# A change to a kernel

A Trainium2 kernel in raw Bass. Each change is traced through the code before it is run; then its result is given, and at the end why.

## The inputs

The reference program's inputs, by name, type and shape:

~~~text
L0_attn_x: float32 [4, 1024, 256]
L0_attn_q_w: float32 [256, 256]
L0_attn_k_w: float32 [256, 256]
L0_attn_v_w: float32 [256, 256]
L0_attn_q_b: float32 [256]
L0_attn_k_b: float32 [256]
L0_attn_v_b: float32 [256]
L0_attn_out_w: float32 [256, 256]
L0_attn_out_b: float32 [256]
L0_ffn_ln1_w: float32 [256]
L0_ffn_ln2_w: float32 [256]
L0_ffn_Wq: float32 [256, 256]
L0_ffn_Wk: float32 [256, 256]
L0_ffn_Wv: float32 [256, 256]
L0_ffn_Wo: float32 [256, 256]
L0_ffn_A: float32 [256, 16]
L0_ffn_B: float32 [16, 1024]
L0_ffn_W_in_base: float32 [1024, 256]
L0_ffn_W_up_base: float32 [1024, 256]
L0_ffn_W_down: float32 [256, 1024]
~~~

## The kernel

This version passes the check below. Parts that the changes do not touch are left out, as marked.

~~~python
from contextlib import ExitStack
import numpy as np
import concourse.bass as bass
from concourse import mybir
F32 = mybir.dt.float32
BF16 = mybir.dt.bfloat16
ALU = mybir.AluOpType
ACT = mybir.ActivationFunctionType
AX = mybir.AxisListType
P = 128
B, S, D = 4, 1024, 256
H, HD = 16, 16
F = 1024
R = 16
KC = D // P
FC = F // P
CH = 512
CT = CH // P
HALVES = S // CH
GH = 4
GROUPS = B * H // GH
GD = GH * HD
NG = H // GH
ST = S // P
# ... lines 25 to 29 left out
AROWS = SROWS + 2
SETS = 3
SCALE = HD ** -0.5
AHEAD = 2
# ... lines 34 to 36 left out
class Program:
    def __init__(self, nc, ctx, a, out):
        self.nc, self.ctx, self.a, self.out = nc, ctx, a, out
    def sb(self, name, shape, dt=F32, ctx=None):
        return (ctx or self.ctx).enter_context(self.nc.sbuf_tensor(name, shape, dt))
    def ps(self, name, shape, ctx, dt=F32):
        return ctx.enter_context(self.nc.psum_tensor(name, shape, dt))
    def sem(self, name):
        return self.ctx.enter_context(self.nc.semaphore(name))
def build(nc, a, out):
    with ExitStack() as ctx:
        p = Program(nc, ctx, a, out)
        p.q_scr = [nc.dram_tensor(f"q_scr{n}", (PARTS, B * D, S), BF16, kind="Internal").ap() for n in range(2)]
        p.k_scr = [nc.dram_tensor(f"k_scr{n}", (PARTS, B * D, S), BF16, kind="Internal").ap() for n in range(2)]
        p.v_scr = [nc.dram_tensor(f"v_scr{n}", (GROUPS, S, GH * VW), F32, kind="Internal").ap() for n in range(2)]
        p.att_scr = [nc.dram_tensor(f"att_scr{n}", (GROUPS, S, GD), F32, kind="Internal").ap() for n in range(2)]
        p.u_scr = nc.dram_tensor("u_scr", (B * S, D), F32, kind="Internal").ap()
        p.zT_scr = nc.dram_tensor("zT_scr", (D, B * S), F32, kind="Internal").ap()
        p.ident = p.sb("ident", [P, P])
        p.ident_bf = p.sb("ident_bf", [P, P], BF16)
        p.causal = p.sb("causal", [P, 2, P], BF16)
        p.eps = p.sb("eps", [P, 2])
        p.x_all = p.sb("x_all", [P, B * ST, D])
# ... lines 60 to 62 left out
        attention(p, 0, causal=False)
        project_ffn(p)
        attention(p, 1, causal=True)
        feed_forward(p)
def constants(p):
    nc = p.nc
    zeroed, shaped = p.sem("const_zeroed"), p.sem("constants_shaped")
    with nc.Block() as block:
        @block.gpsimd
        def _(pool):
            nc.gpsimd.memset(p.ident[:], 0.0).then_inc(zeroed, 1)
            nc.gpsimd.memset(p.ident_bf[:], 0.0).then_inc(zeroed, 1)
            nc.gpsimd.memset(p.causal[:], 0.0).then_inc(zeroed, 1)
# ... lines 76 to 78 left out
            for m in (p.ident, p.ident_bf):
                nc.gpsimd.affine_select(out=m[:], in_=m[:], compare_op=ALU.not_equal, fill=1.0, base=0,
                                        pattern=[[-1, P]], channel_multiplier=1).then_inc(shaped, 1)
            for form, step in ((0, -1), (1, 1)):
                nc.gpsimd.affine_select(out=p.causal[:, form, :], in_=p.causal[:, form, :], compare_op=ALU.is_ge, fill=MASKED, base=0,
                                        pattern=[[step, P]], channel_multiplier=-step).then_inc(shaped, 1)
            pool.wait_ge(shaped, 4)
def wait_apart(p, eng, sem, value):
    eng.wait_ge(sem, value)
    eng.sem_inc(p.waits_apart, 1)
def rows_in(w):
    return w.rearrange("(k p) n -> p k n", p=P)
def store_v(sp, scr, b, h, vout, stored):
    for hg in range(NG):
        sp.dma_start(scr[bass.ds(b * NG + hg, 1), h * CH:(h + 1) * CH, :].rearrange("o (t p) c -> p (o t) c", p=P),
                     vout[:, :, hg * GH:(hg + 1) * GH, :].rearrange("p t h c -> p t (h c)")).then_inc(stored, 16)
def project_rope(p):
    nc, a = p.nc, p.a
    with ExitStack() as ctx:
        def sb(name, shape, dt=F32):
            return p.sb("r_" + name, shape, dt, ctx)
# ... lines 100 to 117 left out
        t_ps = p.ps("r_t_ps", [P, KC, CH], ctx)
        pair_ps = [p.ps(f"r_pair_ps{u}", [P, 2, CH], ctx) for u in range(2)]
        v_ps = p.ps("r_v_ps", [P, CT, D], ctx)
# ... lines 121 to 129 left out
        UB = UC * HALVES
        N_LOADS = 9
        def chunk(b, h):
            return b * HALVES + h
        def unit(b, h, u):
            return b * UB + (h * UC + u)
        with nc.Block() as block:
            @block.sync
            def _(sp):
                for b in range(B):
                    sp.dma_start(p.x_all[:, b * ST:(b + 1) * ST, :],
                                 a["x"][b * S:(b + 1) * S, :].rearrange("(t p) c -> p t c", p=P)).then_inc(x_in[b], 16)
                for u in range(2):
                    sp.sem_inc(parts_free[u], 16)
                    sp.sem_inc(vout_free[u], 16 * NG)
                with sp.Fori(0, B) as b:
                    for h in range(HALVES):
                        for u in range(UC):
                            m = u % KC
                            scr = (p.q_scr if u < KC else p.k_scr)[0]
                            wait_apart(p, sp, part_done[2], unit(b, h, u) + 1)
# ... lines 151 to 158 left out
            def _(pool):
                for h in range(2):
                    nc.gpsimd.memset(vout[h][:], 1.0).then_inc(v_ones, 1)
                pool.sem_inc(sum_done, AHEAD)
                with pool.Fori(0, B) as b:
                    for h in range(HALVES):
                        for u in range(UC):
                            k, n = u % 2, unit(b, h, u)
                            pool.wait_ge(cos_done, n + 1)
                            pool.wait_ge(sin_done, n + 1 + AHEAD)
# ... lines 169 to 174 left out
            def _(act):
# ... lines 176 to 179 left out
                def roots(b):
                    for h in range(HALVES):
                        act.wait_ge(mv_done, CT * (chunk(b, h) + 1))
                        nc.scalar.activation(sd[h][:], mv[h][:, :, 1], ACT.Sqrt, bias=p.eps[:, 0:1]).then_inc(sd_done, 1)
                def split(b, h):
                    act.wait_ge(t_done, chunk(b, h) + 1 + AHEAD)
                    nc.scalar.copy(xnT[h][:], t_ps[:]).then_inc(xnT_done, 1)
                    for u in range(UC):
                        k, n = u % 2, unit(b, h, u)
                        act.wait_ge(parts_free[k], 16 * (b * (UB // 2) + h * (UC // 2) + u // 2 + 1))
                        act.wait_ge(sum_done, n + 1 + AHEAD)
                        nc.scalar.copy(parts[k][:, 0, :], t_sum[k][:]).then_inc(part_done[0], 1)
                        act.wait_ge(rest_done, n + 1)
                        nc.scalar.copy(parts[k][:, 1, :], rest[k][:]).then_inc(part_done[1], 1)
                act.sem_inc(xnT_done, 1)
                roots(0)
                with act.Fori(0, B - 1) as b:
# ... lines 197 to 202 left out
            def _(dve):
# ... lines 204 to 212 left out
                    dve.wait_ge(sd_done, n + 1)
                    nc.vector.reciprocal(rstd[h][:], sd[h][:]).then_inc(rstd_done, 1)
                    dve.wait_ge(rstd_done, n + 1)
                    dve.wait_ge(t_done, n + 1)
                    for t in range(CT):
                        nc.vector.tensor_scalar(xn[h][:, t, :], p.x_all[:, bass.ds(n * CT + t, 1), :].rearrange("p o c -> p (o c)"),
                                                mv[h][:, t, 0:1], rstd[h][:, t:t + 1], ALU.subtract, ALU.mult).then_inc(xn_done, 1)
                def rope(b, h):
                    cols = slice(h * CH, (h + 1) * CH)
                    for u in range(UC):
                        k, n, m, j = u % 2, unit(b, h, u), u % KC, 2 * (u // KC)
                        dve.wait_ge(pair_done, n + 1)
                        dve.wait_ge(sum_done, n + 1)
                        nc.vector.scalar_tensor_tensor(t_cos[k][:], pair_ps[k][:, 0, :], bias[:, j, m:m + 1], cos[:, cols],
                                                       ALU.add, ALU.mult).then_inc(cos_done, 1)
                        nc.vector.scalar_tensor_tensor(t_sin[k][:], pair_ps[k][:, 1, :], bias[:, j + 1, m:m + 1], sin[:, cols],
                                                       ALU.add, ALU.mult).then_inc(sin_done, 1)
                    dve.wait_ge(v_done, chunk(b, h) + 1)
                    dve.wait_ge(vout_free[h], 16 * NG * (b + 1))
                    for t in range(CT):
                        nc.vector.tensor_tensor(vout[h][:, t, :, 0:HD], v_ps[:, t, :].rearrange("p (h c) -> p h c", c=HD),
                                                vbias[:].rearrange("p (h c) -> p h c", c=HD), ALU.add).then_inc(v_copied, 1)
                dve.sem_inc(sin_done, AHEAD)
                dve.sem_inc(v_copied, CT)
                dve.wait_ge(v_ones, 2)
                for b in range(B):
                    dve.wait_ge(x_in[b], 16)
                for h in range(HALVES):
                    norm(0, h)
                for h in range(HALVES):
                    normed(0, h)
                dve.wait_ge(w_in, 16 * N_LOADS)
                with dve.Fori(0, B - 1) as b:
                    rope(b, 0)
                    for h in range(HALVES):
                        norm(b + 1, h)
                    normed(b + 1, 0)
                    rope(b, 1)
                    normed(b + 1, 1)
                rope(B - 1, 0)
                rope(B - 1, 1)
            @block.tensor
            def _(pe):
                pe.sem_inc(t_done, AHEAD)
                pe.wait_ge(w_in, 16 * N_LOADS)
                def project(b, h):
                    n = chunk(b, h)
                    pe.wait_ge(xn_done, CT * (n + 1))
                    pe.wait_ge(xnT_done, n + 1)
                    for kc in range(KC):
                        for t in range(CT):
                            last = nc.tensor.transpose(t_ps[:, kc, t * P:(t + 1) * P], xn[h][:, t, kc * P:(kc + 1) * P], p.ident[:])
                    last.then_inc(t_done, 1)
                    pe.wait_ge(xnT_done, n + 2)
                    pe.wait_ge(v_copied, CT * (n + 1))
                    for t in range(CT):
                        for kc in range(KC):
                            last = nc.tensor.matmul(v_ps[:, t, :], xnT[h][:, kc, t * P:(t + 1) * P], w["v"][:, kc, :],
                                                    start=kc == 0, stop=kc == KC - 1)
                    last.then_inc(v_done, 1)
                    for u in range(UC):
                        m, names = u % KC, (("q", "qr") if u < KC else ("k", "kr"))
                        pe.wait_ge(sin_done, unit(b, h, u) + 1)
                        for j, name in enumerate(names):
                            for kc in range(KC):
                                last = nc.tensor.matmul(pair_ps[u % 2][:, j, :], w[name][:, kc, m * P:(m + 1) * P], xnT[h][:, kc, :],
                                                        start=kc == 0, stop=kc == KC - 1)
                        last.then_inc(pair_done, 1)
                with pe.Fori(0, B) as b:
                    project(b, 0)
                    project(b, 1)
def attention(p, layer, causal):
    nc = p.nc
    q_scr, k_scr, v_scr, att_scr = p.q_scr[layer], p.k_scr[layer], p.v_scr[layer], p.att_scr[layer]
    with ExitStack() as ctx:
        def sb(name, shape, dt=F32):
            return p.sb(f"a{layer}_" + name, shape, dt, ctx)
        def sem(name):
            return p.sem(f"a{layer}_" + name)
        qa = [sb(f"q{s}", [AROWS, GH, S], BF16) for s in range(SETS)]
        ka = [sb(f"k{s}", [AROWS, GH, S], BF16) for s in range(SETS)]
        va = [sb(f"v{s}", [P, ST, GH, VW]) for s in range(SETS)]
        probs = [sb(f"p{j}", [P, GH, S]) for j in range(2)]
        row_max = sb("rmax", [P, GH, ST])
        neg_max = sb("negmax", [GH * ST, 2, P], BF16)
        o_sb = sb("o", [P, S])
        rden = sb("rden", [P, ST * GH])
        o_out = sb("oout", [P, ST * GH, HD])
        ring = [p.ps(f"a{layer}_ring{j}", [P, S], ctx) for j in range(2)]
        s_ps = [p.ps(f"a{layer}_s{j}", [P, CH], ctx) for j in range(2)]
        o_ps = p.ps(f"a{layer}_o_ps", [P, S], ctx)
        loaded, ones_set = [sem(f"loaded{s}") for s in range(SETS)], sem("ones_set")
        ring_full, ring_free = sem("ring_full"), sem("ring_free")
        neg_hi_done, neg_in = sem("neg_hi_done"), sem("neg_in")
        s_full, exp_done, pv_done = sem("s_full"), sem("exp_done"), sem("pv_done")
        o_copied, rden_done, stored = sem("o_copied"), sem("rden_done"), sem("stored")
# ... lines 309 to 340 stand in the diff
            @block.sync
            def _(sp):
                def load(g, s):
                    rows = bass.ds(g * GD, GD)
                    for j in range(len(Q_PARTS)):
                        for t, scr, part in ((qa[s], q_scr, Q_PARTS[j]), (ka[s], k_scr, K_PARTS[j])):
                            sp.dma_start(t[j * HD:(j + 1) * HD, :, :],
                                         scr[part, rows, :].rearrange("(h d) t -> d h t", d=HD)).then_inc(loaded[s], 16)
                    sp.dma_start(va[s][:].rearrange("p t h c -> p t (h c)"),
                                 v_scr[bass.ds(g, 1), :, :].rearrange("o (t p) c -> p (o t) c", p=P)).then_inc(loaded[s], 16)
                def place_max(units_before, s):
                    wait_apart(p, sp, ring_free, units_before + 1 + AHEAD)
                    for j in range(2):
                        sp.dma_start(qa[s][SROWS + j:SROWS + j + 1, :, :].rearrange("o h (t q) -> o (h t) q", q=P),
                                     neg_max[:, j, :]).then_inc(neg_in, 16)
                def store(g, units_before):
# ... lines 357 to 368 stand in the diff
                    load(g, g)
# ... lines 370 to 379 stand in the diff
                for s in range(SETS):
# ... lines 381 to 414 stand in the diff
                def negate(g_of, number, ps):
                    dve.wait_ge(ring_full, number + 1)
                    dve.wait_ge(neg_in, 32 * (g_of + 1))
                    nc.vector.tensor_scalar(neg_max[:, 0, :], ps[0:GH * ST, 0:P], -1.0, None, ALU.mult).then_inc(neg_hi_done, 1)
                    dve.wait_ge(neg_hi_done, g_of + 1)
                    nc.vector.scalar_tensor_tensor(neg_max[:, 1, :], ps[0:GH * ST, 0:P], -1.0, neg_max[:, 0, :],
                                                   ALU.mult, ALU.subtract).then_inc(ring_free, 1)
                def divide(g, number, ps):
                    o_t = ps[:].rearrange("p (n c) -> p n c", c=VW)
                    dve.wait_ge(ring_full, number + 1)
                    dve.wait_ge(stored, 16 * (g + 1))
                    nc.vector.reciprocal(rden[:], o_t[:, :, HD]).then_inc(rden_done, 1)
# ... lines 427 to 444 stand in the diff
                negate(0, SCORES, slot(SCORES))
# ... lines 446 to 459 stand in the diff
                        hi = min(width, lo + CH)
                        diagonal = causal and hi == width
                        last = nc.tensor.matmul(ps[:, lo:hi], qa[s][0:SROWS, h, qt * P:(qt + 1) * P], ka[s][0:SROWS, h, lo:hi],
                                                start=True, stop=not diagonal)
# ... lines 464 to 474 stand in the diff
                    last.then_inc(ring_full, 1)
                def weigh(g, s, kt, c):
# ... lines 477 to 551 stand in the diff
                     scr[bass.ds(b * NG + hg, 1), h * CH:(h + 1) * CH, :].rearrange("o (t p) c -> p (o t) c", p=P)).then_inc(loaded, 16)
def tile_of(x, n):
    return x[:, bass.ds(n, 1), :].rearrange("p o c -> p (o c)")
def project_ffn(p):
    nc, a = p.nc, p.a
    with ExitStack() as ctx:
        def sb(name, shape, dt=F32):
            return p.sb("f_" + name, shape, dt, ctx)
        def sem(name):
            return p.sem("f_" + name)
        w = {n: sb(f"w_{n}", [P, KC, D]) for n in ("out", "q2", "k2", "v2")}
        ln1, obias = sb("ln1", [P, KC]), sb("obias", [P, D])
        att = [sb(f"att{h}", [P, CT, D]) for h in range(2)]
        attT = [sb(f"attT{h}", [P, KC, CH]) for h in range(2)]
        y = [sb(f"y{h}", [P, CT, D]) for h in range(2)]
        yn = [sb(f"yn{h}", [P, CT, D]) for h in range(2)]
        u = [sb(f"u{h}", [P, CT, D]) for h in range(2)]
        z = [sb(f"z{h}", [P, CT, D]) for h in range(2)]
        zT = [sb(f"zT{h}", [P, KC, CH]) for h in range(2)]
        square = sb("square", [P, CT, D])
        stats = [[sb(f"stats{j}{h}", [P, CT, 6]) for h in range(2)] for j in range(2)]
        mv = [[sb(f"mv{j}{h}", [P, CT, 2]) for h in range(2)] for j in range(2)]
        ssum = [sb(f"ssum{h}", [P, CT]) for h in range(2)]
        sd = [[sb(f"sd{j}{h}", [P, CT]) for h in range(2)] for j in range(3)]
        rstd = [[sb(f"rstd{j}{h}", [P, CT]) for h in range(2)] for j in range(3)]
        rest = [sb(f"rest{k}", [P, CH]) for k in range(2)]
        parts = [sb(f"parts{k}", [P, PARTS, CH], BF16) for k in range(2)]
        vout = [sb(f"v{h}", [P, CT, H, VW]) for h in range(2)]
        t_ps = p.ps("f_t_ps", [P, KC, CH], ctx)
        y_ps = p.ps("f_y_ps", [P, CT, D], ctx)
        v_ps = p.ps("f_v_ps", [P, CT, D], ctx)
        unit_ps = [p.ps(f"f_unit_ps{k}", [P, CH], ctx) for k in range(2)]
        w_in, w_scaled, v_ones = sem("w_in"), sem("w_scaled"), sem("v_ones")
        att_in = [sem(f"att_in{h}") for h in range(2)]
        t_done, tT_done = sem("t_done"), sem("tT_done")
        yps_done, y_done, yn_done, x1_done = sem("yps_done"), sem("y_done"), sem("yn_done"), sem("x1_done")
        stats_done, mv_done = [sem(f"stats_done{j}") for j in range(2)], [sem(f"mv_done{j}") for j in range(2)]
        sd_done, rstd_done = [sem(f"sd_done{j}") for j in range(3)], [sem(f"rstd_done{j}") for j in range(3)]
        u_done, square_done, z_done = sem("u_done"), sem("square_done"), sem("z_done")
        unit_done, rest_done = sem("unit_done"), sem("rest_done")
        part_done = [sem(f"part{n}_done") for n in range(PARTS)]
        v_done, v_copied = sem("v_done"), sem("v_copied")
        parts_free = [sem(f"parts_free{k}") for k in range(2)]
        vout_free = [sem(f"vout_free{h}") for h in range(2)]
        u_free = [sem(f"u_free{h}") for h in range(2)]
        zT_free = [sem(f"zT_free{h}") for h in range(2)]
        UC = 2 * KC
        UB = UC * HALVES
        N_LOADS = 6
        def chunk(b, h):
            return b * HALVES + h
        def unit(b, h, i):
            return b * UB + (h * UC + i)
        def fill(b, which, h):
            return b * 2 * HALVES + (which * HALVES + h)
        with nc.Block() as block:
            @block.sync
            def _(sp):
                def load(b, h):
                    wait_apart(p, sp, t_done, fill(b, 0, h) + 1)
                    load_attention(sp, p.att_scr[0], b, h, att[h], att_in[h])
                def stores(b, h):
                    n = chunk(b, h)
                    wait_apart(p, sp, u_done, CT * (n + 1))
                    sp.dma_start(p.u_scr[bass.ds(n * CH, CH), :].rearrange("(t p) c -> p t c", p=P), u[h][:]).then_inc(u_free[h], 16)
                    wait_apart(p, sp, tT_done, fill(b, 1, h) + 2)
                    sp.dma_start(p.zT_scr[:, bass.ds(n * CH, CH)].rearrange("(k p) t -> p k t", p=P), zT[h][:]).then_inc(zT_free[h], 16)
                    for i in range(UC):
                        m = i % KC
                        scr = (p.q_scr if i < KC else p.k_scr)[1]
                        wait_apart(p, sp, part_done[2], unit(b, h, i) + 1)
                        sp.dma_start(scr[:, bass.ds(b * D + m * P, P), h * CH:(h + 1) * CH].rearrange("a r t -> r a t"),
                                     parts[i % 2][:]).then_inc(parts_free[i % 2], 16)
                    wait_apart(p, sp, v_copied, CT * (n + 2))
                    store_v(sp, p.v_scr[1], b, h, vout[h], vout_free[h])
                for h in range(2):
                    sp.sem_inc(parts_free[h], 16)
                    sp.sem_inc(u_free[h], 16)
                    sp.sem_inc(zT_free[h], 16)
                    sp.sem_inc(vout_free[h], 16 * NG)
                load(0, 0)
                load(0, 1)
                with sp.Fori(0, B - 1) as b:
# ... lines 635 to 646 left out
            def _(pool):
                for h in range(2):
                    nc.gpsimd.memset(vout[h][:], 1.0).then_inc(v_ones, 1)
                with pool.Fori(0, B) as b:
                    for h in range(HALVES):
# ... lines 652 to 655 left out
                    for h in range(HALVES):
                        for i in range(UC):
                            pool.wait_ge(part_done[1], unit(b, h, i) + 1)
                            nc.gpsimd.tensor_tensor(parts[i % 2][:, 2, :], rest[i % 2][:], parts[i % 2][:, 1, :], ALU.subtract).then_inc(part_done[2], 1)
            @block.scalar
            def _(act):
# ... lines 662 to 665 left out
                act.sem_inc(tT_done, 1)
# ... lines 667 to 669 left out
                with act.Fori(0, B) as b:
                    for h in range(HALVES):
                        act.wait_ge(t_done, fill(b, 0, h) + 1 + 2 * HALVES)
                        nc.scalar.copy(attT[h][:], t_ps[:]).then_inc(tT_done, 1)
                    for j in range(2):
                        for h in range(HALVES):
                            root(b, h, j)
                    for h in range(HALVES):
# ... lines 678 to 685 left out
                    for h in range(HALVES):
                        act.wait_ge(zT_free[h], 16 * (b + 1))
                        act.wait_ge(t_done, fill(b, 1, h) + 1 + 2 * HALVES)
                        nc.scalar.copy(zT[h][:], t_ps[:]).then_inc(tT_done, 1)
                        for i in range(UC):
                            k, n = i % 2, unit(b, h, i)
                            act.wait_ge(parts_free[k], 16 * (b * (UB // 2) + h * (UC // 2) + i // 2 + 1))
                            act.wait_ge(unit_done, n + 1)
                            nc.scalar.copy(parts[k][:, 0, :], unit_ps[k][:]).then_inc(part_done[0], 1)
                            act.wait_ge(rest_done, n + 1 + AHEAD)
                            nc.scalar.copy(parts[k][:, 1, :], rest[k][:]).then_inc(part_done[1], 1)
            @block.vector
            def _(dve):
# ... lines 699 to 711 left out
                dve.sem_inc(v_copied, CT)
                dve.sem_inc(y_done, CT)
                dve.sem_inc(rest_done, AHEAD)
# ... lines 715 to 719 left out
                with dve.Fori(0, B) as b:
                    for h in range(HALVES):
# ... lines 722 to 725 left out
                    for h in range(HALVES):
# ... lines 727 to 729 left out
                    for h in range(HALVES):
# ... lines 731 to 734 left out
                    for h in range(HALVES):
                        moments(b, h, 1, lambda tile, t: tile_of(p.x_all, tile), x1_done)
                    for h in range(HALVES):
# ... lines 738 to 742 left out
                    for h in range(HALVES):
# ... lines 744 to 746 left out
                    for h in range(HALVES):
# ... lines 748 to 751 left out
                        for i in range(UC):
                            k, n = i % 2, unit(b, h, i)
# ... lines 754 to 756 left out
            def _(pe):
                def turn(b, which, h, src, ready):
                    pe.wait_ge(ready, 16 * NG * (b + 1) if which == 0 else CT * (chunk(b, h) + 1))
                    pe.wait_ge(tT_done, fill(b, which, h) + 1)
                    for kc in range(KC):
                        for t in range(CT):
                            last = nc.tensor.transpose(t_ps[:, kc, t * P:(t + 1) * P], src[:, t, kc * P:(kc + 1) * P], p.ident[:])
                    last.then_inc(t_done, 1)
                    pe.wait_ge(tT_done, fill(b, which, h) + 2)
                def by_tokens(ps, srcT, weight, done):
                    for t in range(CT):
                        for kc in range(KC):
                            last = nc.tensor.matmul(ps[:, t, :], srcT[:, kc, t * P:(t + 1) * P], weight[:, kc, :],
                                                    start=kc == 0, stop=kc == KC - 1)
                    last.then_inc(done, 1)
                pe.sem_inc(t_done, 2 * HALVES)
                pe.wait_ge(w_in, 16 * N_LOADS)
                pe.wait_ge(w_scaled, 3 * KC)
                with pe.Fori(0, B) as b:
                    for h in range(HALVES):
# ... lines 777 to 779 left out
                    for h in range(HALVES):
# ... lines 781 to 783 left out
                        for i in range(UC):
                            m, name = i % KC, ("q2" if i < KC else "k2")
                            pe.wait_ge(rest_done, unit(b, h, i) + 1)
# ... lines 787 to 790 left out
def feed_forward(p):
    nc, a = p.nc, p.a
    with ExitStack() as ctx:
        def sb(name, shape, dt=F32):
            return p.sb("g_" + name, shape, dt, ctx)
# ... lines 796 to 816 left out
        t_ps = p.ps("g_t_ps", [P, KC, CH], ctx)
        gate_ps = [p.ps(f"g_gate_ps{j}", [P, CH], ctx) for j in range(2)]
        up_ps = [p.ps(f"g_up_ps{j}", [P, CH], ctx) for j in range(2)]
        down_ps = p.ps("g_down_ps", [P, CT, D], ctx)
# ... lines 821 to 829 left out
        def chunk(b, h):
            return b * HALVES + h
        with nc.Block() as block:
            @block.sync
            def _(sp):
# ... lines 835 to 840 left out
                def store(b, h):
                    n = chunk(b, h)
                    wait_apart(p, sp, result_done, CT * (n + 2))
                    sp.dma_start(p.out[bass.ds(n * CH, CH), :].rearrange("(t p) c -> p t c", p=P), result[h][:]).then_inc(result_free[h], 16)
                for h in range(2):
                    sp.sem_inc(result_free[h], 16)
                load(0, 0)
                load(0, 1)
                with sp.Fori(0, B - 1) as b:
                    for h in range(HALVES):
                        store(b, h)
                        load(b + 1, h)
                store(B - 1, 0)
                store(B - 1, 1)
# ... lines 855 to 857 left out
            def _(pool):
                nc.gpsimd.memset(a_pad[:], 0.0).then_inc(zeroed, 1)
                nc.gpsimd.memset(b_pad[:], 0.0).then_inc(zeroed, 1)
                pool.sem_inc(result_done, CT)
                with pool.Fori(0, B) as b:
                    for h in range(HALVES):
# ... lines 864 to 869 left out
            def _(act):
# ... lines 871 to 877 left out
                nc.scalar.copy(woa[:], t_ps[:, :, 0:P]).then_inc(woa_done, 1)
                def low_rank(b, h):
                    n = chunk(b, h)
                    act.wait_ge(t_done, n + 1)
                    nc.scalar.copy(attT[:], t_ps[:]).then_inc(attT_done, 1)
# ... lines 883 to 894 left out
                with act.Fori(0, B) as b:
# ... lines 896 to 902 left out
            def _(dve):
                dve.sem_inc(modh_done, 1)
                dve.sem_inc(hidden_done, AHEAD)
                dve.sem_inc(m_done, CT)
                dve.sem_inc(mn_done, 2 * CT)
# ... lines 908 to 939 left out
                with dve.Fori(0, B) as b:
# ... lines 941 to 947 left out
            def _(pe):
                def low_rank(b, h):
# ... lines 950 to 952 left out
                    for kc in range(KC):
                        for t in range(CT):
                            last = nc.tensor.transpose(t_ps[:, kc, t * P:(t + 1) * P], att[h][:, t, kc * P:(kc + 1) * P], p.ident[:])
                    last.then_inc(t_done, 1)
                    pe.wait_ge(attT_done, n + 1)
                    for j, (weight, src) in enumerate(((woa, attT), (a_ln, zT[h]))):
# ... lines 959 to 972 left out
                def down(b, h):
                    n = chunk(b, h)
                    pe.wait_ge(hidden_done, FC * (n + 1) + AHEAD)
# ... lines 976 to 989 left out
                with pe.Fori(0, B) as b:
# ... lines 991 to 996 left out
def constant_arrays():
# ... lines 998 to 1001 left out
    sign = np.where(np.arange(P) % HD < half, np.float32(-1), np.float32(1))[:, None]
# ... lines 1003 to 1006 left out
def kernel(**inputs):
# ... lines 1008 to 1031 left out
    for name, value in data.items():
        value = np.ascontiguousarray(value)
        arrays["in_" + name] = value
        args[name] = nc.dram_tensor("in_" + name, value.shape, mybir.dt.from_np(value.dtype), kind="ExternalInput").ap()
    out = nc.dram_tensor("out_x", (B * S, D), F32, kind="ExternalOutput").ap()
# ... lines 1037 to 1039 left out
~~~

## The check

Each version is built for the chip and then run in the instruction-level simulator with its race detector on. The run must end, and the outputs must be finite and agree with the reference within bounds. A version can fail by a data race, a semaphore race, a deadlock, NaN or inf, wrong values, a read of memory that it has not written, or a refusal by the build. The simulator fills memory that was never written with NaN and refuses most reads of bytes that still belong to an earlier tile.

## Change 1, to the kernel above

~~~diff
--- before.py
+++ after.py
@@ -309,32 +309,42 @@
         LOADS = 2 * len(Q_PARTS) + 1
         STEPS = ST * GH
         TURN = 2 * GH
-        MAX_AT = STEPS - 4
+        SCORES = GH * ST
+        LEAD = 12 if causal else 6
+        MAX_AT = STEPS - LEAD
         OUT_AT = GH + 2
-        SCORES = GH * ST
         RG = SCORES + 2
         assert RG % 2 == 0
-        def scores_of(n):
-            return range(min(SCORES, -(-n * SCORES // MAX_AT)), min(SCORES, -(-(n + 1) * SCORES // MAX_AT)))
         def first_q(kt):
             return kt * P if causal else 0
         def banks_of(kt):
             return [(c, max(first_q(kt), c * CH), (c + 1) * CH) for c in range(HALVES) if first_q(kt) < (c + 1) * CH]
-        exp_no = {}
+        exp_no, add_no = {}, {}
         for kt in range(ST):
+            for c, _, _ in banks_of(kt):
+                add_no[kt, c] = len(add_no)
             for h in range(GH):
                 for c, _, _ in banks_of(kt):
                     exp_no[kt, h, c] = len(exp_no)
-        EXPS = len(exp_no)
+        EXPS, ADDS = len(exp_no), len(add_no)
         EXPS_UNTIL = [1 + max(n for (kt, _, _), n in exp_no.items() if kt <= last) for last in range(ST)]
         assert EXPS % 2 == 0
-        EARLY = scores_of(TURN - 1)[-1] + 1
+        EARLY = LEAD + TURN
         START = SCORES + 1 + EARLY
-        in_body = [("score", u) for u in range(EARLY, SCORES)] + [("max", 0)]
-        for n in range(TURN):
-            in_body += [("score", u) for u in scores_of(n)] + [("out", 0)] * (n == OUT_AT)
+        body_steps = list(range(TURN, STEPS)) + list(range(TURN))
+        def units_of(n, inner):
+            units = [("score", n + LEAD) if n < MAX_AT and inner else ("next", n - MAX_AT if inner else n + LEAD)]
+            if n % 2 and n - 1 == MAX_AT:
+                units.append(("max", 0))
+            if n % 2 and n - 1 == OUT_AT:
+                units.append(("out", 0))
+            return units
+        in_body = [unit for j, n in enumerate(body_steps) for unit in units_of(n, j < STEPS - TURN)]
         place = {unit: n for n, unit in enumerate(in_body)}
-        assert len(in_body) == RG
+        in_last = [unit for unit in in_body if unit[0] != "next"]
+        last_place = {unit: n for n, unit in enumerate(in_last)}
+        assert len(in_body) == RG and LEAD % 2 == 0 and TURN % 2 == 0
+        END = START + (GROUPS - 2) * RG + len(in_last)
         def slot(number):
             return ring[number % 2]
         with nc.Block() as block:
@@ -357,12 +367,12 @@
                     wait_apart(p, sp, ring_free, units_before + 1 + AHEAD)
                     sp.dma_start(att_scr[bass.ds(g, 1), :, :].rearrange("o (t p) c -> p (o t) c", p=P),
                                  o_out[:].rearrange("p (t h) c -> p t (h c)", h=GH)).then_inc(stored, 16)
-                def body(g, k, more, g_last=False):
-                    place_max(START + g * RG + place["max", 0], (k + 1) % SETS)
+                def body(g, k, more, where):
+                    place_max(START + g * RG + where["max", 0], (k + 1) % SETS)
                     if more:
-                        wait_apart(p, sp, pv_done, ST * (g + 1) + AHEAD)
+                        wait_apart(p, sp, pv_done, ADDS * (g + 1))
                         load(g + SETS, k)
-                    store(g, START + g * RG + (place["out", 0] if g_last is False else place["max", 0] + 1))
+                    store(g, START + g * RG + where["out", 0])
                 sp.sem_inc(stored, 16)
                 sp.sem_inc(neg_in, 32)
                 for g in range(SETS):
@@ -370,10 +380,10 @@
                 place_max(SCORES, 0)
                 with sp.Fori(0, (GROUPS - SETS) // SETS) as i:
                     for k in range(SETS):
-                        body(i * SETS + k, k, True)
+                        body(i * SETS + k, k, True, place)
                 for g in range((GROUPS - SETS) // SETS * SETS, GROUPS - 1):
-                    body(g, g % SETS, g + SETS < GROUPS, g == GROUPS - 2)
-                store(GROUPS - 1, START + (GROUPS - 1) * RG - EARLY)
+                    body(g, g % SETS, g + SETS < GROUPS, last_place if g == GROUPS - 2 else place)
+                store(GROUPS - 1, END)
                 sp.wait_ge(stored, 16 * (GROUPS + 1))
             @block.gpsimd
             def _(pool):
@@ -381,34 +391,41 @@
                     nc.gpsimd.memset(ka[s][SROWS:AROWS, :, :], 1.0).then_inc(ones_set, 1)
             @block.scalar
             def _(act):
-                def exps(g, kt):
-                    act.wait_ge(pv_done, ST * g + kt + 1)
-                    for h in range(GH):
+                def exps(g, kt, before=None, heads=range(GH)):
+                    if heads[0] == 0 and kt >= 2:
+                        act.wait_ge(pv_done, ADDS * g + add_no[kt - 2, HALVES - 1] + 1)
+                    elif heads[0] == 0 and before is not None:
+                        act.wait_ge(pv_done, ADDS * before + add_no[ST - 2 + kt, HALVES - 1] + 1)
+                    for h in heads:
                         for c, lo, hi in banks_of(kt):
                             n = exp_no[kt, h, c]
                             act.wait_ge(s_full, EXPS * g + n + 1)
                             nc.scalar.activation(probs[kt % 2][:, h, lo:hi], s_ps[n % 2][:, lo - c * CH:hi - c * CH], ACT.Exp,
                                                  scale=SCALE).then_inc(exp_done, 1)
-                def copy_o(g):
-                    act.wait_ge(pv_done, ST * (g + 1) + AHEAD)
-                    nc.scalar.copy(o_sb[:], o_ps[:]).then_inc(o_copied, 1)
+                def copy_o(g, c):
+                    kt = max(kt for kt, bank in add_no if bank == c)
+                    act.wait_ge(pv_done, ADDS * g + add_no[kt, c] + 1)
+                    nc.scalar.copy(o_sb[:, c * CH:(c + 1) * CH], o_ps[:, c * CH:(c + 1) * CH]).then_inc(o_copied, 1)
                 act.sem_inc(exp_done, AHEAD)
-                act.sem_inc(o_copied, 1)
+                act.sem_inc(o_copied, HALVES)
                 exps(0, 0)
                 exps(0, 1)
                 with act.Fori(0, GROUPS - 1) as g:
                     for kt in range(2, ST):
                         exps(g, kt)
-                    exps(g + 1, 0)
-                    copy_o(g)
-                    exps(g + 1, 1)
+                    exps(g + 1, 0, g)
+                    copy_o(g, 0)
+                    exps(g + 1, 1, g, range(2))
+                    copy_o(g, 1)
+                    exps(g + 1, 1, g, range(2, GH))
                 for kt in range(2, ST):
                     exps(GROUPS - 1, kt)
-                copy_o(GROUPS - 1)
+                for c in range(HALVES):
+                    copy_o(GROUPS - 1, c)
             @block.vector
             def _(dve):
                 def maximum(u, number, ps):
-                    h, qt = divmod(u, ST)
+                    qt, h = divmod(u, GH)
                     dve.wait_ge(ring_full, number + 1)
                     width = (qt + 1) * P if causal else S
                     nc.vector.tensor_reduce(row_max[:, h, qt:qt + 1], ps[:, 0:width], AX.X, ALU.max).then_inc(ring_free, 1)
@@ -427,18 +444,15 @@
                     dve.wait_ge(rden_done, g + 1)
                     nc.vector.tensor_tensor(o_out[:], o_t[:, :, 0:HD], rden[:].unsqueeze(2).to_broadcast([P, ST * GH, HD]),
                                             ALU.mult).then_inc(ring_free, 1)
-                def body(g, last):
-                    for n, (kind, u) in enumerate(in_body):
+                def body(g, units):
+                    for n, (kind, u) in enumerate(units):
                         number, ps = START + g * RG + n, slot(START + n)
                         if kind == "max":
                             negate(g + 1, number, ps)
-                        elif kind == "score" and not (last and n > place["max", 0]):
+                        elif kind == "out":
+                            divide(g, number, ps)
+                        else:
                             maximum(u, number, ps)
-                        elif kind == "out" and not last:
-                            divide(g, number, ps)
-                    if last:
-                        n = place["max", 0] + 1
-                        divide(g, START + g * RG + n, slot(START + n))
                 dve.sem_inc(ring_free, AHEAD)
                 for u in range(SCORES):
                     maximum(u, u, slot(u))
@@ -446,14 +460,13 @@
                 for u in range(EARLY):
                     maximum(u, SCORES + 1 + u, slot(SCORES + 1 + u))
                 with dve.Fori(0, GROUPS - 2) as g:
-                    body(g, False)
-                body(GROUPS - 2, True)
-                end = START + (GROUPS - 1) * RG - EARLY
-                divide(GROUPS - 1, end, slot(end))
+                    body(g, in_body)
+                body(GROUPS - 2, in_last)
+                divide(GROUPS - 1, END, slot(END))
             @block.tensor
             def _(pe):
                 def score(s, u, number, ps):
-                    h, qt = divmod(u, ST)
+                    qt, h = divmod(u, GH)
                     width = (qt + 1) * P if causal else S
                     pe.wait_ge(ring_free, number + 1)
                     for lo in range(0, width, CH):
@@ -464,11 +477,11 @@
                     if causal:
                         last = nc.tensor.matmul(ps[:, width - P:width], p.ident_bf[:], p.causal[:, 0, :], start=False, stop=True)
                     last.then_inc(ring_full, 1)
-                def turn_max(number, scores_end, ps):
-                    pe.wait_ge(ring_free, scores_end + AHEAD)
+                def turn_max(number, ps, read):
+                    pe.wait_ge(ring_free, read + AHEAD)
                     nc.tensor.transpose(ps[0:GH * ST, 0:P], row_max[:].rearrange("p h t -> p (h t)"), p.ident[:]).then_inc(ring_full, 1)
                 def turn_out(g, number, ps):
-                    pe.wait_ge(o_copied, g + 2)
+                    pe.wait_ge(o_copied, HALVES * (g + 2))
                     pe.wait_ge(ring_free, number + 1)
                     for t in range(ST):
                         last = nc.tensor.transpose(ps[:, t * P:(t + 1) * P], o_sb[:, t * P:(t + 1) * P], p.ident[:])
@@ -477,75 +490,81 @@
                     for bank, lo, hi in banks_of(kt):
                         if bank != c:
                             continue
+                        pe.wait_ge(exp_done, EXPS * g + EXPS_UNTIL[kt] + AHEAD)
+                        if kt == 0:
+                            pe.wait_ge(o_copied, HALVES * g + c + 1)
                         for h in range(GH):
                             last = nc.tensor.matmul(o_ps[h * VW:(h + 1) * VW, lo:hi], va[s][:, kt, h, :], probs[kt % 2][:, h, lo:hi],
                                                     start=kt == 0, stop=kt == (hi // P - 1 if causal else ST - 1))
-                        if c == HALVES - 1:
-                            last.then_inc(pv_done, 1)
-                def steps(g, s, n0, n1, s_next, numbered, before):
-                    for n in range(n0, n1):
+                        last.then_inc(pv_done, 1)
+                def keys_by_queries(g, s, n):
+                    kt, h = divmod(n, GH)
+                    if n == 0:
+                        pe.wait_ge(neg_in, 32 * (g + 2))
+                    for c, lo, hi in banks_of(kt):
+                        m = exp_no[kt, h, c]
+                        pe.wait_ge(exp_done, EXPS * g + m + 1)
+                        diagonal = causal and lo == kt * P
+                        last = nc.tensor.matmul(s_ps[m % 2][:, lo - c * CH:hi - c * CH], ka[s][:, h, kt * P:(kt + 1) * P],
+                                                qa[s][:, h, lo:hi], start=True, stop=not diagonal)
+                        if diagonal:
+                            last = nc.tensor.matmul(s_ps[m % 2][:, lo - c * CH:lo - c * CH + P], p.ident_bf[:], p.causal[:, 1, :],
+                                                    start=False, stop=True)
+                        last.then_inc(s_full, 1)
+                def steps(g, s, n0, n1, before, between):
+                    for n in range(n0, n1, 2):
                         kt, h = divmod(n, GH)
-                        todo = [] if s_next is None else list(scores_of(n))
-                        for j, (c, lo, hi) in enumerate(banks_of(kt)):
-                            m = exp_no[kt, h, c]
-                            if n == 0 and j == 0:
-                                pe.wait_ge(neg_in, 32 * (g + 2))
-                            pe.wait_ge(exp_done, EXPS * g + m + 1)
-                            diagonal = causal and lo == kt * P
-                            last = nc.tensor.matmul(s_ps[m % 2][:, lo - c * CH:hi - c * CH], ka[s][:, h, kt * P:(kt + 1) * P],
-                                                    qa[s][:, h, lo:hi], start=True, stop=not diagonal)
-                            if diagonal:
-                                last = nc.tensor.matmul(s_ps[m % 2][:, lo - c * CH:lo - c * CH + P], p.ident_bf[:], p.causal[:, 1, :],
-                                                        start=False, stop=True)
-                            last.then_inc(s_full, 1)
-                            if todo:
-                                u = todo.pop(0)
-                                score(s_next, u, *numbered(("score", u)))
-                        for u in todo:
-                            score(s_next, u, *numbered(("score", u)))
-                        if n == MAX_AT and s_next is not None:
-                            number, ps = numbered(("max", 0))
-                            turn_max(number, number, ps)
-                        if n == OUT_AT and before is not None:
-                            turn_out(before[0], *numbered(("out", 0)))
-                        if h % 2 and (kt or before is not None):
-                            pg, ps_, pkt = (g, s, kt - 1) if kt else (*before, ST - 1)
-                            if h == 1:
-                                pe.wait_ge(exp_done, EXPS * pg + EXPS_UNTIL[pkt] + AHEAD)
-                                if pkt == 0:
-                                    pe.wait_ge(o_copied, pg + 1)
-                            weigh(pg, ps_, pkt, h // 2)
-                def body(g, k, i, last):
-                    def numbered(unit):
-                        n = place[unit]
-                        if last and unit[0] == "out":
-                            n = place["max", 0] + 1
-                        return START + g * RG + n, slot(START + n)
-                    nxt = (k + 1) % SETS
-                    steps(g, k, TURN, STEPS, nxt, numbered, None)
-                    if not last:
-                        pe.wait_ge(loaded[(k + 2) % SETS], 16 * LOADS * (i + (k + 2) // SETS + 1))
-                    steps(g + 1, nxt, 0, TURN, None if last else (k + 2) % SETS, numbered, (g, k))
-                pe.sem_inc(pv_done, AHEAD)
+                        keys_by_queries(g, s, n)
+                        between(n)
+                        between(n + 1)
+                        keys_by_queries(g, s, n + 1)
+                        if kt:
+                            weigh(g, s, kt - 1, h // 2)
+                        elif before is not None:
+                            weigh(*before, ST - 1, h // 2)
+                def body(g, k, i, units):
+                    where = {unit: n for n, unit in enumerate(units)}
+                    sets = {"score": (k + 1) % SETS, "next": (k + 2) % SETS}
+                    def between(inner):
+                        def make(n):
+                            for unit in units_of(n, inner):
+                                if unit not in where:
+                                    continue
+                                kind, u = unit
+                                number, ps = START + g * RG + where[unit], slot(START + where[unit])
+                                if kind == "max":
+                                    turn_max(number, ps, START + g * RG + where["score", SCORES - 1] + 1)
+                                elif kind == "out":
+                                    turn_out(g, number, ps)
+                                else:
+                                    if kind == "next" and u == 0:
+                                        pe.wait_ge(loaded[sets[kind]], 16 * LOADS * (i + (k + 2) // SETS + 1))
+                                    score(sets[kind], u, number, ps)
+                        return make
+                    steps(g, k, TURN, STEPS, None, between(True))
+                    steps(g + 1, (k + 1) % SETS, 0, TURN, (g, k), between(False))
+                def first_between(n):
+                    u = n + LEAD
+                    score(1, u, SCORES + 1 + u, slot(SCORES + 1 + u))
                 pe.wait_ge(ones_set, SETS)
                 pe.wait_ge(loaded[0], 16 * LOADS)
                 for u in range(SCORES):
                     score(0, u, u, slot(u))
-                turn_max(SCORES, SCORES, slot(SCORES))
+                turn_max(SCORES, slot(SCORES), SCORES)
                 pe.wait_ge(loaded[1], 16 * LOADS)
-                steps(0, 0, 0, TURN, 1, lambda unit: (SCORES + 1 + unit[1], slot(SCORES + 1 + unit[1])), None)
+                for u in range(LEAD):
+                    score(1, u, SCORES + 1 + u, slot(SCORES + 1 + u))
+                steps(0, 0, 0, TURN, None, first_between)
                 with pe.Fori(0, (GROUPS - SETS) // SETS) as i:
                     for k in range(SETS):
-                        body(i * SETS + k, k, i, False)
+                        body(i * SETS + k, k, i, in_body)
                 for g in range((GROUPS - SETS) // SETS * SETS, GROUPS - 1):
-                    body(g, g % SETS, g // SETS, g == GROUPS - 2)
+                    body(g, g % SETS, g // SETS, in_last if g == GROUPS - 2 else in_body)
                 g, k = GROUPS - 1, (GROUPS - 1) % SETS
-                steps(g, k, TURN, STEPS, None, None, None)
-                pe.wait_ge(exp_done, EXPS * (g + 1) + AHEAD)
+                steps(g, k, TURN, STEPS, None, lambda n: None)
                 for c in range(HALVES):
                     weigh(g, k, ST - 1, c)
-                end = START + g * RG - EARLY
-                turn_out(g, end, slot(end))
+                turn_out(g, END, slot(END))
 def load_attention(sp, scr, b, h, att, loaded):
     for hg in range(NG):
         sp.dma_start(att[:, :, hg * GD:(hg + 1) * GD],
~~~

### Trace

1. Hunks in order.
   - Constants: `LEAD` (12 causal, 6 otherwise), `MAX_AT`, `add_no`/`ADDS`, `EARLY = LEAD + TURN`, `units_of`, `in_body`, `in_last` and `END` replace `scores_of`.
   - SP: `body` takes `where`; its `pv_done` threshold becomes `ADDS * (g + 1)`.
   - ACT: `exps` gets its own `pv_done` waits and a head range; `copy_o` works one bank at a time; `o_copied` starts at 2.
   - DVE: `maximum` orders units as `qt, h = divmod(u, GH)`; `body` walks a unit list that holds "next" scores.
   - PE: `score` follows the same order; `turn_max` takes `read`; `weigh` waits itself and increments `pv_done` per bank; `steps` is paired; `body` emits score/next/max/out.
   - Buffers: `row_max`, `ring`, `s_ps`, `o_ps`, `o_sb`, `probs`. Semaphores: `ring_full`, `ring_free`, `pv_done`, `o_copied`, `exp_done`, `loaded`.

2. Numbers: GROUPS 16, GH 4, ST 8, so STEPS 32, TURN 8, SCORES 32, RG 34. Layer 0 has LEAD 6, MAX_AT 26, EARLY 14, START = 32+1+14 = 47. Its `in_body`: n = 8..25 gives score 14..31 (18 units, places 0..17). n = 26 gives next 0 (place 18). n = 27 gives next 1 (place 19) and then max (place 20), because `n % 2 and n - 1 == MAX_AT` fires at 27. n = 28..31 gives next 2..5, n = 0..7 gives next 6..13, with out after n = 7. Total 18+14+2 = 34, so `assert len(in_body) == RG` holds. Layer 1: score 20..31, next 0..11, next 12..19, again 34, with max after next 1.

3. Can the prologue go wrong? `turn_max(SCORES, slot(SCORES), SCORES)` waits `ring_free` 34, which is the initial 2 plus all 32 maxima. The early scores come after it as numbers 33 onward, and DVE runs `negate(0, ...)`, which needs `ring_full` 33 (the transpose finished), before those maxima rewrite `row_max`. Closed by `dve.wait_ge(ring_full, number + 1)` in `negate`.

4. Does the body keep that order? Take layer 0, g = 0: score 31 is number 47+17 = 64, next 0 is 65, next 1 is 66, max is 67. PE's `between(26)` and `between(27)` issue 65, 66, 67 in a row. `score` waits `number + 1`: 66 for next 0 and 67 for next 1. `ring_free` starts at 2, so 67 means units 0..64 are released.
   The max passes `read = START + g * RG + where["score", SCORES - 1] + 1` = 65, so `pe.wait_ge(ring_free, read + AHEAD)` waits for 67. That is the very value next 1 already waited for. It proves that score 31 was read, and nothing about 65.

5. Which ring buffer does number 67 write? `slot(67)` is ring[1]; `slot(65)` is also ring[1]. Next 0 filled both banks of ring[1], and DVE must reduce `ps[:, 0:width]` with width 1024 out of it. Reuse needs unit 65 released, that is `ring_free` >= 68, the `number + 1` that `score` and `turn_out` apply. `turn_max` has no such wait. After next 0 and next 1 are issued, the transpose can write `ps[0:32, 0:128]` in bank 0 of ring[1] while `maximum(0, 65, ring[1])` still reads that bank, or before it starts. DVE's only wait there is `ring_full` 66, which PE met with next 0 itself and which orders nothing against 67. The Trainium skill's PSUM page says a TensorE write and a VectorE read on the same bank and quadrant are not arbitrated, and raise a collision error.

6. Does another wait happen to put 65's reduction before the transpose? Between next 1 and max PE executes nothing else: `steps` calls `between(n)` and `between(n + 1)` adjacently, and `keys_by_queries(g, s, 27)` follows them. Its `exp_done` wait would come too late and concerns ACT anyway. No line closes the question.

7. `row_max` has the same trouble from the other side. Next 0 gives qt = 0, h = 0, so DVE writes `row_max[:, 0, 0:1]` for group g+2 at unit 65; next 1 writes `row_max[:, 1, 0:1]` at 66. The transpose at 67 reads all of `row_max` for group g+1. DVE's order is 65, 66, then `negate`, and the maxima at 65 and 66 wait only for `ring_full` 66 and 67, both met before the transpose finishes. DVE's write and PE's read of those columns are therefore unordered. There is only one `row_max`, `sb("rmax", [P, GH, ST])`. Forcing the transpose behind 65 would still let it read a maximum of the wrong group in column 0.

8. Does the last body share it? `in_last` drops the "next" units, so max directly follows score 31 and `read` equals its number; the wait `number + 2` covers everything. Groups 0..13 in both layers have the fault; g = 14 does not.

9. Could a deadlock come earlier? `pv_done` counts one per (kt, c). `exps` kt = 2 of group 0 waits `add_no[0, 1] + 1`, and PE issues `weigh(0, 0, 0, c)` in steps 4..7 of the prologue, after EXPS_UNTIL[0] + 2; ACT does `exps(0, 0)` with no `pv_done` wait. At the turn, `exps(g + 1, 0, g)` needs `weigh(g, 6)`, issued with the kt = 7 steps. `copy_o(g, 0)` needs `weigh(g, 7)`, issued with the kt = 0 steps. `turn_out` at n = 7 needs `copy_o(g, 1)`, which ACT does after heads 0 and 1 of kt = 1, whose keys are steps 4 and 5, already issued. No cycle shows.

10. `weigh` at kt = 0 of group g+1 needs `o_copied >= 2(g+1) + c + 1`; the initial 2 plus per-bank copies give 2(g+1)+1 after `copy_o(g, 0)`, so bank 0 is ordered, and bank 1 likewise. The first "next" unit waits for `loaded[(k + 2) % SETS]`: g = 0 gives set 2 at 16 * LOADS, which the initial loads satisfy. On SP, `place_max` uses START + g*RG + place of max, matching the DVE order.

11. Weighing: the two unordered pairs of steps 5 and 7 both arise in the first body of the first attention layer, before any output depends on them. Lack of ordering does not depend on timing; the race detector should name ring[1] or `row_max`. Wrong maxima would be a later and softer consequence, since a shared offset largely cancels in softmax. Builder refusal and deadlock have no support in the printed lines. The forecast is a data race.

Verdict before the run: it fails with a data race (chance of passing: 4 in 100).

### Result

The version failed with a data race.

~~~text
PsumBankConflict: PSUM bank conflict (core 0): DVE READ(a0_ring1) and the earlier PE WRITE(a0_ring1) both use PSUM bank 2, partitions 0-31, and nothing orders them: the earlier instruction is PE instruction #488 and engine DVE is only synchronized with PE instructions through #485.
Prior Instruction I-2435 :  PE Matmult wait:S[a0_ring_free]>=R[PE_tmp_2429] out=[dt.float32@a0_ring1_set:[[1024, 32], [1, 128]]] in=[dt.float32@ident_set:[[128, 128], [1, 128]], dt.float32@a0_rmax_set:[[32, 128], [1, 32]]] start_tensor_calc=True stop_tensor_calc=True is_transpose=True tile_size=(128, 32) tile_position=(0, 0)  update:S[a0_ring_full]++1
Current Instruction I-1803 : DVE TensorReduce wait:S[a0_ring_full]>=R[DVE_tmp_1800] out=[dt.float32@a0_rmax_set:[[32, 128], [1, 1]]] in=[dt.float32@a0_ring1_set:[[1024, 128], [1, 1024]]] op=AluOpType.max axis=AxisListType.X  update:S[a0_ring_free]++1
~~~

## Trying a fix

Step 5 found this race, step 7 its `row_max` twin. PE #488 is the transpose; DVE, reducing a0_ring1, knows PE only through #485, next 0's last matmul. Only moving `max` directly behind score 31 cures both; waiting for unit 65 would leave the overwritten `row_max` columns.

~~~diff
--- before.py
+++ after.py
@@ -335,6 +335,6 @@
         def units_of(n, inner):
             units = [("score", n + LEAD) if n < MAX_AT and inner else ("next", n - MAX_AT if inner else n + LEAD)]
-            if n % 2 and n - 1 == MAX_AT:
-                units.append(("max", 0))
+            if n == MAX_AT:
+                units.insert(0, ("max", 0))
             if n % 2 and n - 1 == OUT_AT:
                 units.append(("out", 0))
~~~

In layer 0, group 0, max becomes 65 and next 0 becomes 66. `read` is then 65, so the wait for 67 proves every earlier unit released. `negate` waits for the transpose before DVE reaches the next maxima, which protects `row_max`. The list still has 34 units, `in_last` keeps its order, and every engine takes its numbers from the same lists. PE waits only on maxima already fed. A hidden fault elsewhere in the large change is the main risk. Chance of passing: 91 in 100.

The patched version passed the check.

The run confirms that with max directly behind score 31 nothing unordered is left that the check sees; the patched version was not run on a chip. It cures the fault. It gives up the two next scores that PE issued between score 31 and the transpose. "Only moving `max` directly behind score 31 cures both" is false: a wait for `number + 1` added in `turn_max` beside the wait for `read + AHEAD`, together with a separate `row_max` per group in flight, would also order both.

## Why change 1 failed

The rule is that a TensorE write and a VectorE read may not share a PSUM bank and quadrant at once. It comes from the Trainium skill's PSUM page, which says that the chip raises an error and may return wrong data; a chip is exposed to it too (not run). Before the change max followed the last score directly and `scores_end` was its own number, so its wait covered every earlier unit.

The trace in hindsight. Step 5 decided it, and step 7 named the second hazard, the shared `row_max`. The message does not name that one; in the patched version both next scores follow the transpose, and `negate` waits for it before their maxima run.

One step has a false part. Step 9: "`copy_o(g, 0)` needs `weigh(g, 7)`" holds only for layer 0. In the causal layer `banks_of(kt)` includes bank 0 only while `kt * P` is below 512, so its last `kt` is 3. The absence of a cycle there is unaffected.

The result leaves the no-deadlock reading of step 9 untested for the failing version; the patched version ran to its end.

To carry over. When units are inserted between a producer and the step that used to follow it in a two-buffer ring, take that step's free-buffer wait from its own number, and keep the wait for the last producer of the data it reads. Also check whether the inserted units overwrite the data that step still reads.
